# A change to a kernel

A Trainium2 kernel in raw Bass. Each change is traced through the code before it is run; then its result is given, and at the end why.

## The kernel

This version passes the check below. Parts that the changes do not touch are left out, as marked.

~~~python
from contextlib import ExitStack
import concourse.bass as bass
from concourse import mybir
ALU = mybir.AluOpType
ACT = mybir.ActivationFunctionType
AX = mybir.AxisListType
F32 = mybir.dt.float32
F16 = mybir.dt.float16
I32 = mybir.dt.int32
def decoder_layer(nc, stage_out, x, ctx_t, dca_t, w_attn, w_ctx, w_kg2, b_kg2, b_g, b_q, b_kv, b_dca,
                  cols_n, b_o, w_gate, b_gate, w1, w2, out):
    B, L, D = x.shape
    P = 128
    KC = D // P
# ... lines 15 to 21 left out
    BLK = 32
    NBLK = L // BLK
    KTW = [BLK * (i + 1) for i in range(NBLK)]
    KTO = [sum(KTW[:i]) for i in range(NBLK)]
    KTN = sum(KTW)
    E = w_gate.shape[0]
    HID = w1.shape[2]
    N = B * L
# ... lines 30 to 44 left out
    x3_dram = nc.dram_tensor("x3_scratch", (N, D), F32).ap()
# ... lines 46 to 48 left out
    with ExitStack() as ctx:
        def sem(name):
            return ctx.enter_context(nc.semaphore(name))
        def sems(name, n):
            return [sem(f"{name}{i}") for i in range(n)]
# ... lines 54 to 57 left out
        logit_all = keep("logit_all", [P, B * E])
# ... lines 59 to 63 left out
        bgate_sb = keep("bgate_sb", [P, E])
# ... lines 65 to 85 left out
        wgate_sb = sb("wgate_sb", [P, KC, 32])
        lgT = sb("lgT", [P, L])
        sum_e = sb("sum_e", [P, E])
# ... lines 89 to 109 left out
        xn = sb("xn", [P, D])
        xth = sb("xth", [P, KC, L], F16)
        xtl = sb("xtl", [P, KC, L], F16)
        kg1 = sb("kg1", [P, L])
# ... lines 114 to 118 left out
        dk = sb("dk", [P, 2, KTN])
        qeo = [sb(f"qeo{i}", [P, 2 * NBLK, 2, BLK]) for i in range(2)]
        kt = [sb(f"kt{i}", [P, 2, KTN]) for i in range(2)]
# ... lines 122 to 124 left out
        gate = [sb(f"gate{i}", [P, D]) for i in range(2)]
        scm = sb("scm", [P, 4 * 2 * NBLK * 2 * BLK])
# ... lines 127 to 146 left out
        pr = [sb(f"pr{i}", [P, HEADS * L]) for i in range(2)]
        pT = [sb(f"pT{i}", [P, KC, L]) for i in range(KC)]
        ch = sb("ch", [P, KC, L], F16)
# ... lines 150 to 156 stand in the diff
        dca_w = [[flat(pT[0]).bitcast(F16), flat(pT[1]).bitcast(F16)], [xn3[:, :].bitcast(F16), xn2[:, :].bitcast(F16)]]
        dca32 = flat(qT).rearrange("p (k n) -> p k n", k=CC)
# ... lines 159 to 197 left out
        take = fb("take", [P, E, B])
# ... lines 199 to 241 left out
        psum_all = ctx.enter_context(nc.psum_tensor("ps", [P, 4 * 1024], F32))
        psum = [psum_all[:, i * 1024:(i + 1) * 1024] for i in range(4)]
        a0, a1 = psum[0][:, 0:512], psum[0][:, 512:1024]
        b0, b1 = psum[1][:, 0:512], psum[1][:, 512:1024]
# ... lines 246 to 251 stand in the diff
        consts_a1_in, consts_b_in = sem("consts_a1_in"), sem("consts_b_in")
        stage_in = sems("stage_in", NSTAGE)
        cent, cent_done, stage_hi, stage_lo = map(sem, ("cent", "cent_done", "stage_hi", "stage_lo"))
        dca_in, dca_split, dca_ps, dca_out, dca_stored = map(sem, (
            "dca_in", "dca_split", "dca_ps", "dca_out", "dca_stored"))
        pool_const, dve_const = sem("pool_const"), sem("dve_const")
        ctx_in = sems("ctx_in", 2)
        kdca_in, vdca_in = sem("kdca_in"), sems("vdca_in", 2)
        stat, dev = sems("stat", 3), sems("dev", 3)
        hq, hv, hdev = (sems(n, 3) for n in ("hq", "hv", "hdev"))
        xn_r, xt_ps, xth_r, xtl_r = map(sem, ("xn_r", "xt_ps", "xth_r", "xtl_r"))
        kg1_ps, qk_ps, kg2_ps, v_ps, g_ps = map(sem, ("kg1_ps", "qk_ps", "kg2_ps", "v_ps", "g_ps"))
        kg1_r, lsig, sums, dk_r, eq_r, dke_r, qk_r = map(sem, (
            "kg1_r", "lsig", "sums", "dk_r", "eq_r", "dke_r", "qk_r"))
        v_r, gf_r, ge_r, gate_r = map(sem, ("v_r", "gf_r", "ge_r", "gate_r"))
        sc_ps, scm_r = sem("sc_ps"), sem("scm_r")
        oT_ps, oT_r, o_ps, on_r, og_r, ot_ps, oth_r, otl_r, wo_ps, x1_r = map(sem, (
            "oT_ps", "oT_r", "o_ps", "on_r", "og_r", "ot_ps", "oth_r", "otl_r", "wo_ps", "x1_r"))
        cth_r, ctl_r, kv_ps, kv_ev, kb_r, vb_r = map(sem, ("cth_r", "ctl_r", "kv_ps", "kv_ev", "kb_r", "vb_r"))
        kn_r, kT_ps, kT_r = map(sem, ("kn_r", "kT_ps", "kT_r"))
        xn2_r, x2_ps, x2h_r, x2l_r, q_ps, bq_r = map(sem, ("xn2_r", "x2_ps", "x2h_r", "x2l_r", "q_ps", "bq_r"))
        qn_r, qT_ps, qT_r = map(sem, ("qn_r", "qT_ps", "qT_r"))
        xs_ps, shift = sem("xs_ps"), sem("shift")
# ... lines 275 to 281 stand in the diff
        SCT_PS, DIG_PS = 1, 1 + len(SHIFTS)
        idx_r, no_token_st = sem("idx_r"), sem("no_token_st")
        oh_r, list_ps, list_r = sem("oh_r"), sem("list_ps"), sem("list_r")
        w_in = sems("w_in", NST)
        w_hi, w_lo, xg_in = sem("w_hi"), sem("w_lo"), sems("xg_in", CAP // P)
        half_used = sems("half_used", 2)
        xgT_ps, xgh_r, xgl_r = sem("xgT_ps"), sem("xgh_r"), sem("xgl_r")
        h_ps, hg_r, hh_r, hl_r, h_used = map(sem, ("h_ps", "hg_r", "hh_r", "hl_r", "h_used"))
        y_ev, y_st = sem("y_ev"), sem("y_st")
        y_in, comb, out_st = sems("y_in", NG), sem("comb"), sem("out_st")
        slot_put, slot_in, part_in, last_st = map(sem, ("slot_put", "slot_in", "part_in", "last_st"))
        def heads(ap):
            return ap.rearrange("p (h c) -> p h c", c=DV)
        def per_head(ap):
# ... lines 296 to 310 stand in the diff
            for t in range(LAGS):
                if t in first:
                    first[t]()
                body(fixed(t))
            with eng.Fori(LAGS // 2, B // 2) as j:
                for u in range(2):
                    body([(2 * j + (u - k), (u - k) % 2, j + (u - k) // 2) for k in range(LAGS)])
            drain(*[(b, b % 2, b // 2) for b in range(B - LAGS + 1, B)])
        def seq(b):
            return bass.ds(b * D, D)
# ... lines 321 to 374 left out
        def _(sp):
            sp.dma_start(x_all[:, 0:D], x[0]).then_inc(x_in[0], 16)
            def weights(n):
                if n >= NSTAGE:
                    sp.wait_ge(stage_lo, n - NSTAGE + 2)
                sp.dma_start(staged(n), pieces[n][0]).then_inc(stage_in[n % NSTAGE], 16)
            def load_x(n):
                lo, hi = XPARTS[n]
                sp.dma_start(x_all[:, lo * D:hi * D].rearrange("p (b d) -> p b d", d=D),
                             x[lo:hi].rearrange("b p d -> p b d")).then_inc(x_in[n], 16)
# ... lines 385 to 387 left out
            sp.wait_ge(dve_const, 1)
            with nc.allow_non_contiguous_dma(reason="the bias of the decay as a row"):
                for dst, src in consts_a1:
                    sp.dma_start(dst, src).then_inc(consts_a1_in, 16)
# ... lines 392 to 397 left out
            sp.dma_start(dca32, dca_t.rearrange("(k p) n -> p k n", p=P)).then_inc(dca_in, 16)
            load_x(2)
            with nc.allow_non_contiguous_dma(reason="router weights, one column of E per row of D"):
                for dst, src in consts_b:
                    sp.dma_start(dst, src).then_inc(consts_b_in, 16)
            for n in range(NSTAGE, len(pieces)):
                weights(n)
            for t in range(4):
                sp.wait_ge(dca_out, t + 1)
                sp.dma_start(dca_dram[(t // 2) * P:(t // 2 + 1) * P, (t % 2) * D:(t % 2 + 1) * D],
                             dca_o[t]).then_inc(dca_stored, 16)
            sp.wait_ge(dca_stored, 64)
            def k_dca(s):
                b, par, half = s
                after(sp, kT_ps, b, ago=1)
                sp.dma_start(kraw[KEYS:P, :], dca_dram[bass.ds(b * NDCA, NDCA), 0:D]).then_inc(kdca_in, 16)
            def v_dca(s):
                b, par, half = s
                after(sp, pv_ps, b, ago=2)
                sp.dma_start(vx[par][KEYS:P, :], dca_dram[bass.ds(b * NDCA, NDCA), D:2 * D]).then_inc(vdca_in[par], 16)
            def context(s):
                b, par, half = s
                if not isinstance(b, int) or b >= 1:
                    after(sp, ctl_r, b, ago=2)
                    load_ctx(b, par)
            def store_x3(s):
                b, par, half = s
                after(sp, xn3_r, b)
                sp.dma_start(x3_dram[bass.ds(b * P, P), :], xn3[:, :]).then_inc(x3_st, 16)
            def body(s):
                on(s[0], context)
                on(s[1], k_dca)
# ... lines 430 to 448 stand in the diff
                sp.dma_start(staging(e, n).rearrange("p (k n) -> p k n", k=k), src).then_inc(loaded(e, n)[0], 16)
            def load_pieces(e, ns):
                for n in ns:
                    if isinstance(e, int) and e == 0 and n > W_AHEAD[-1]:
                        sp.wait_ge(w_lo, n - W_AHEAD[-1])
                    elif not isinstance(e, int) or e > 0:
                        sp.wait_ge(w_lo, e * W_PIECES + (n + 1 - NST))
                    load_piece(e, n)
            def store_results(e):
                for t in range(CAP // P):
                    sp.wait_ge(y_ev, 4 * e + (t + 1))
                    sp.dma_start(y_dram[bass.ds(e * CAP + t * P, P), :], y_sb[:, t, :]).then_inc(y_st, 16)
# ... lines 461 to 473 left out
            sp.wait_ge(slot_put, 16 * B)
            sp.dma_start(slot_id_w[:, :, :], slot_dram[(E - 1) * CAP:E * CAP, :].rearrange("(t p) c -> p t c", p=P)).then_inc(slot_in, 16)
            load_pieces(E - 1, SECOND_HALF[NST:])
            for g in range(NG):
                n = B // NG
                sp.wait_ge(comb, B + n * (g + 1))
                sp.dma_start(out_rows[g * n * L:(g + 1) * n * L, :].rearrange("(b p) d -> p b d", p=P),
                             x_all[:, g * n * D:(g + 1) * n * D].rearrange("p (b d) -> p b d", d=D)).then_inc(out_st, 16)
            sp.wait_ge(out_st, 16 * NG)
            sp.wait_ge(last_st, 16 * (CAP // P))
        @block.gpsimd
        def _(pool):
# ... lines 486 to 506 left out
            def deviation(s, n):
                b, par, half = s
                after(pool, stat[n], b, nth=3, per=3)
                pool.tensor_tensor(vare[n][:, :], aggr[n][:, 1:2], eps_row[:, n:n + 1], ALU.add).then_inc(dev[n], 1)
# ... lines 511 to 517 left out
            def head_deviation(s, n):
                b, par, half = s
                after(pool, hv[n], b)
                pool.tensor_tensor(hve[n][:, :], hvar[n][:, :], eps_head[:, n, :], ALU.add).then_inc(hdev[n], 1)
# ... lines 522 to 541 left out
            def gate_silu(s):
                b, par, half = s
                after(pool, ge_r, b, nth=3, per=3)
                pool.tensor_tensor(gate[par][:, :], gf[:, :], ge[:, :], ALU.mult).then_inc(gate_r, 1)
            def gated(s):
# ... lines 547 to 549 left out
                pool.tensor_tensor(od[:, :], od[:, :], gate[par][:, :], ALU.mult).then_inc(og_r, 1)
            def k_bias(s):
# ... lines 552 to 554 left out
                pool.tensor_tensor(kraw[:, :], kraw[:, :], bkv_sb[:, 0:D], ALU.add).then_inc(kb_r, 1)
            def v_bias(s):
# ... lines 557 to 559 left out
                pool.tensor_tensor(vx[par][:, :], vx[par][:, :], bkv_sb[:, D:2 * D], ALU.add).then_inc(vb_r, 1)
            def out_bias(s):
                b, par, half = s
                after(pool, xn2_r, b)
                pool.tensor_tensor(x_all[:, seq(b)], x_all[:, seq(b)], bo_sb[:, :], ALU.add).then_inc(xbo_r, 1)
            def probs(s, rnd):
# ... lines 566 to 571 left out
                pool.tensor_tensor(p3[:, :, KEYS:L], p3[:, :, KEYS:L],
                                   rr[:, 1].unsqueeze(2).to_broadcast([P, 8, NDCA]), ALU.mult).then_inc(pr_r[rnd], 1)
# ... lines 574 to 591 left out
            def drain(p, q, r):
# ... lines 593 to 606 left out
                after(pool, xn3_r, q[0], ago=1)
                deviation(q, 2)
                after(pool, xn3_r, r[0], ago=1)
                deviation(r, 2)
            def route_constants():
# ... lines 612 to 623 left out
                                   pattern=[[-(P // E), E], [0, P // E]], channel_multiplier=1).then_inc(route_const, 1)
                pool.wait_ge(route_const, 7)
# ... lines 626 to 632 stand in the diff
            pool.iota(hi_id[:, :], [[1, E * CAP // P]], base=0, channel_multiplier=0, allow_small_or_imprecise_dtypes=True)
            pool.wait_ge(route_const, 9)
            pool.affine_select(out=tri_in[:, :], in_=tri_in[:, :], compare_op=ALU.is_ge, fill=0.0, base=0,
                               pattern=[[1, P]], channel_multiplier=-1).then_inc(route_const, 1)
            def gather(e):
# ... lines 638 to 640 left out
                for t in range(CAP // P):
                    n = e * (CAP // P) + t
                    pool.indirect_dma_start(out=xg32[:, t, :], out_offset=None, in_=x3_dram,
                                            in_offset=bass.IndirectOffsetOnAxis(ap=token_of[:, n:n + 1], axis=0),
                                            bounds_check=N - 1, oob_is_err=False).then_inc(xg_in[t], 16)
            pool.wait_ge(x3_st, 16 * B)
# ... lines 647 to 650 left out
            for b in range(B):
                pool.indirect_dma_start(out=slot_dram, out_offset=bass.IndirectOffsetOnAxis(ap=idx_put[:, b:b + 1], axis=0),
# ... lines 653 to 680 left out
        def _(act):
# ... lines 682 to 690 left out
            def weights_attention():
                act.wait_ge(consts_a1_in, 16 * len(consts_a1))
                act.activation(wkg1h[:, :, 0:DK], KG_STAGE, ACT.Copy, scale=WS).then_inc(stage_hi, 1)
            def second_hi():
                act.wait_ge(dca_in, 16)
                act.activation(dca_h, dca32, ACT.Copy, scale=XS).then_inc(dca_split, 1)
                split_hi(4)
            def second_out():
                for t in range(4):
                    act.wait_ge(dca_ps, t + 1)
                    act.activation(dca_o[t], psum[2 + t // 2][:, (t % 2) * 512:(t % 2 + 1) * 512], ACT.Copy, scale=UN).then_inc(dca_out, 1)
# ... lines 702 to 704 left out
            def take(dst, ps, scale, done):
                act.activation(dst, ps, ACT.Copy, scale=scale).then_inc(done, 1)
            def cols(ps):
                return ps.rearrange("p (k n) -> p k n", k=KC)
# ... lines 709 to 713 left out
            def kg1_out(s):
# ... lines 715 to 717 left out
                act.activation(kg1[:, :], a1[:, 0:L], ACT.Identity, scale=UN, bias=kg_one[:, :]).then_inc(kg1_r, 1)
# ... lines 719 to 722 left out
            def log_sigmoid(s):
                b, par, half = s
                after(act, kg2_ps, b)
                act.activation(zl[:, :], a0[:, 0:QK], ACT.Abs).then_inc(lsig, 1)
# ... lines 727 to 738 left out
            def k_decay(s):
                after(act, dk_r, s[0])
                act.activation(dk[:, :, :], dk[:, :, :], ACT.Exp, scale=1.0 / NORM).then_inc(dke_r, 1)
# ... lines 742 to 775 left out
            def ctx_hi(s):
# ... lines 777 to 779 left out
                act.activation(cth[:, :, :], ctx32[par][:, :, :], ACT.Copy, scale=XS).then_inc(cth_r, 1)
# ... lines 781 to 788 left out
            def k_out(s):
                after(act, kT_ps, s[0])
                act.activation(kT[:, :, 0:KEYS], cols(c0)[:, :, 0:KEYS], ACT.Identity, scale=head_cols[:, 2:3], bias=head_cols[:, 3:4])
                act.activation(kT[:, :, KEYS:L], cols(c0)[:, :, KEYS:L], ACT.Identity, scale=head_cols[:, 4:5], bias=head_cols[:, 5:6]).then_inc(kT_r, 1)
            def x2_hi(s):
                after(act, x2_ps, s[0])
                take(x2h[:, :, :], cols(c0), XS, x2h_r)
            def q_square(s):
                b, par, half = s
                if isinstance(b, int) and b == 0:
# ... lines 799 to 801 left out
            def q_out(s):
                after(act, qT_ps, s[0])
                act.activation(qT[:, :, :], cols(c0), ACT.Identity, scale=head_cols[:, 0:1], bias=head_cols[:, 1:2]).then_inc(qT_r, 1)
# ... lines 805 to 809 left out
            def p_out(s, r):
                after(act, pT_ps, s[0], nth=r + 1, per=4)
                take(pT[r][:, :, :], cols(d0 if r % 2 else d1), 1.0, pT_r)
# ... lines 813 to 829 stand in the diff
                on(s[0], row_norm, 0, xn, xn_r)
                on(s[2], q_square)
                on(s[3], p_out, 0)
                on(s[3], p_out, 1)
                on(s[0], x_hi)
                on(s[1], o_out)
                on(s[3], p_out, 2)
                on(s[3], p_out, 3)
# ... lines 838 to 847 left out
                on(s[1], o_hi)
                on(s[0], k_decay)
# ... lines 850 to 861 stand in the diff
                after(act, hdev[n], s[0], nth=1, per=2)
                act.activation(hrs[n][:, :], hln[n][:, :], ACT.Exp, scale=-0.5).then_inc(hdev[n], 1)
            def drain(p, q, r):
                k_square(q)
                head_deviation(q, 1)
                q_square(q)
                p_out(p, 0)
# ... lines 869 to 916 stand in the diff
            act.activation(ed[:, :], ldiff[:, :], ACT.Exp).then_inc(route_act, 1)
            def split_piece(e, n):
                _, dst, _, k = w_piece(e, n)
                act.wait_ge(*loaded(e, n))
                act.activation(dst, staging(e, n).rearrange("p (k n) -> p k n", k=k), ACT.Copy, scale=WS).then_inc(w_hi, 1)
            def tokens_hi(e):
                for t in range(4):
                    act.wait_ge(xgT_ps, 4 * e + (t + 1))
                    act.activation(xgh[:, :, t * P:(t + 1) * P], cols(psum[t % 2][:, 0:512]),
                                   ACT.Copy, scale=XS).then_inc(xgh_r, 1)
            def gelu(e, f):
                n = e * (2 * FH) + f
                act.wait_ge(h_ps, n + 1)
                if not (isinstance(e, int) and e == 0 and f < 2):
                    act.wait_ge(hl_r, n - 1)
                act.activation(hg[f % 2], psum[f % 2][:, 512:1024], ACT.Gelu, scale=UN).then_inc(hg_r, 1)
            def expert(e, more):
                for f in range(2 * FH):
                    gelu(e, f)
                    if f < FH and f % 2 == 0:
                        if not (isinstance(e, int) and e == 0):
# ... lines 938 to 953 left out
        def _(pe):
# ... lines 955 to 958 left out
            def turn(ps, src, done):
                for c in range(KC):
                    last = nc.tensor.transpose(ps[:, c * P:(c + 1) * P], src[:, c * P:(c + 1) * P], ident[:, :])
                last.then_inc(done, 1)
# ... lines 963 to 1007 left out
            def a1_kg2(s):
# ... lines 1009 to 1014 left out
                last.then_inc(kg2_ps, 1)
# ... lines 1016 to 1021 left out
            def a1_g(s, ks):
# ... lines 1023 to 1026 left out
            def a2_scores(s):
# ... lines 1028 to 1037 left out
                last.then_inc(sc_ps, 1)
            def a2_o(s):
# ... lines 1040 to 1048 left out
                last.then_inc(oT_ps, 1)
# ... lines 1050 to 1089 left out
            def b1_qT(s):
# ... lines 1091 to 1093 left out
                turn(c0, qraw[:, :], qT_ps)
# ... lines 1095 to 1106 left out
            def b2_turn(s, r):
                b, par, half = s
                after(pe, pr_r[r // 2], b)
                if r >= 2:
                    after(pe, pT_r, b, nth=r - 1, per=4)
                elif r == 1:
# ... lines 1113 to 1122 stand in the diff
                    rr, c = 2 * (r // 2) + i % 2, 2 * (r % 2) + i // 2
                    last = nc.tensor.transpose(ps[:, i * L:(i + 1) * L], pg[:, rr * KC + c, :], ident[:, :])
                last.then_inc(pT_ps, 1)
            def b2_pv(s):
# ... lines 1127 to 1129 left out
                for h in range(HEADS):
                    c, rr = h // 4, h % 4
                    last = nc.tensor.matmul(d1[32 * rr:32 * rr + 32, c * L:(c + 1) * L], vx[par][:, h * DV:(h + 1) * DV],
                                            pT[2 * (rr // 2) + c // 2][:, 2 * (c % 2) + rr % 2, :], start=True, stop=True)
                last.then_inc(pv_ps, 1)
            def b2_wo(s):
                b, par, half = s
# ... lines 1137 to 1158 stand in the diff
                on(s[3], b2_turn, 0)
                on(s[3], b2_turn, 1)
                on(s[0], a1_turn)
                on(s[1], a2_o)
                on(s[3], b2_turn, 2)
                on(s[2], b1_kT)
                on(s[3], b2_turn, 3)
# ... lines 1166 to 1173 left out
                on(s[2], b1_scores, 1)
                on(s[1], a2_turn)
# ... lines 1176 to 1187 stand in the diff
                                     same_e[:, :, :].rearrange("p e r -> p (e r)").unsqueeze(1).to_broadcast([P, 4, P]),
                                     start=True, stop=True)
            def drain(p, q, r):
                pe.wait_ge(route_const, 8)
                a2_scores(r)
                b1_q(q)
# ... lines 1194 to 1250 stand in the diff
                    pe.wait_ge(rep_r, b // 4 + 1)
                last = nc.tensor.transpose(psum_all[:, b * P:(b + 1) * P], big[0][:, b * P:(b + 1) * P], ident[:, :])
# ... lines 1253 to 1346 left out
        def _(dve):
# ... lines 1348 to 1358 left out
            dve.tensor_scalar(pair_half[:, 0:1], half_id[:, :], -UN / DK, UN, ALU.mult, ALU.add).then_inc(dve_const, 1)
            dve.memset(psum[1][:, :], 0.0)
            dve.memset(d0, 0.0)
            dve.memset(scm[:, :], 0.0).then_inc(dve_const, 1)
            def low(dst, src, scale, hi):
                return dve.scalar_tensor_tensor(dst, src, scale, hi, ALU.mult, ALU.subtract)
            def centre_heads(ap, sums_ap, n):
                dve.tensor_reduce(sums_ap, ap, AX.X, ALU.add).then_inc(cent, 1)
                dve.wait_ge(cent, 2 * n - 1)
                return dve.scalar_tensor_tensor(ap, sums_ap.unsqueeze(len(sums_ap.shape)).to_broadcast(list(sums_ap.shape) + [DV]),
                                                -1.0 / DV, ap, ALU.mult, ALU.add).then_inc(cent, 1)
# ... lines 1370 to 1407 left out
            def cols(ps):
                return ps.rearrange("p (k n) -> p k n", k=KC)
# ... lines 1410 to 1420 left out
            def head_var(s, n, sq):
                after(dve, hq[n], s[0])
                dve.tensor_reduce(hvar[n][:, :], heads(sq[:, :]), AX.X, ALU.add).then_inc(hv[n], 1)
# ... lines 1424 to 1426 left out
            def a1_stats(s):
                b, par, half = s
                if isinstance(b, int):
                    for n in x_loaded(b):
                        dve.wait_ge(x_in[n], 16)
# ... lines 1432 to 1434 left out
            def a1_low(s):
                after(dve, xth_r, s[0])
                low(xtl[:, :, :], cols(a0), XS, xth[:, :, :]).then_inc(xtl_r, 1)
# ... lines 1438 to 1442 left out
            def a1_sums(s):
                b, par, half = s
                after(dve, lsig, b, nth=3, per=3)
                dve.scalar_tensor_tensor(lsg[:, :], a0[:, 0:QK], 0.0, zl[:, :], ALU.min, ALU.subtract).then_inc(sums, 1)
                after(dve, sums, b, nth=1, per=3)
                dve.tensor_tensor_scan(G[:, :], carry[:, :], lsg[:, :], 0.0, ALU.mult, ALU.add).then_inc(sums, 1)
# ... lines 1449 to 1451 left out
                dve.tensor_tensor(dq[:, :].rearrange("p (n t) -> p n t", t=BLK), G3,
                                  G3[:, :, m:m + 1].to_broadcast([P, 2 * NBLK, BLK]), ALU.subtract).then_inc(sums, 1)
# ... lines 1454 to 1456 left out
            def a1_decayed(s):
# ... lines 1458 to 1470 left out
                last.then_inc(qk_r, 1)
                if first(b, 0):
                    split_low(3)
            def a1_gate(s):
                after(dve, g_ps, s[0])
                dve.scalar_tensor_tensor(gf[:, :], a1, UN, bg_sb[:, :], ALU.mult, ALU.add).then_inc(gf_r, 1)
# ... lines 1477 to 1479 left out
            def a1_gate_floor(s):
                after(dve, gf_r, s[0], nth=1, per=2)
                dve.tensor_scalar(ge[:, :], gf[:, :], GATE_FLOOR, None, ALU.max).then_inc(gf_r, 1)
            def a2_mask(s, part):
                if part == D0_MASK:
                    wait_apart(sc_ps, s[0] + 1)
# ... lines 1486 to 1488 left out
                dve.copy_predicated(groups(scm[:, lo:lo + n * 2 * L]), mask, groups(src)).then_inc(scm_r, 1)
# ... lines 1490 to 1495 left out
            def a2_low(s):
                after(dve, oth_r, s[0])
                low(otl[:, :, :], cols(b0), XS, oth[:, :, :]).then_inc(otl_r, 1)
                if first(s[0], 0):
                    weights_cross()
            def a2_residual(s):
                b, par, half = s
                after(dve, wo_ps, b)
                dve.scalar_tensor_tensor(x_all[:, seq(b)], b1, UN, x_all[:, seq(b)], ALU.mult, ALU.add).then_inc(x1_r, 1)
            def b1_stats(s):
                b, par, half = s
                wait_apart(x1_r, b + 1)
# ... lines 1508 to 1516 left out
            def b1_low(s):
                after(dve, x2h_r, s[0])
                low(x2l[:, :, :], cols(c0), XS, x2h[:, :, :]).then_inc(x2l_r, 1)
# ... lines 1520 to 1545 left out
            def b2_low(s):
                after(dve, ch_r, s[0])
                low(cl[:, :, :], cols(d1), XS, ch[:, :, :]).then_inc(cl_r, 1)
            def b2_residual(s):
                b, par, half = s
                after(dve, xo_ps, b)
                after(dve, xbo_r, b)
                dve.scalar_tensor_tensor(x_all[:, seq(b)], d0, UN, x_all[:, seq(b)], ALU.mult, ALU.add).then_inc(x2_r, 1)
# ... lines 1554 to 1603 left out
            def drain(p, q, r):
# ... lines 1605 to 1623 left out
                b2_residual(p)
# ... lines 1625 to 1635 left out
                refined(r, 2)
                b1_q_norm(r)
# ... lines 1638 to 1647 stand in the diff
                b2_residual(r)
                after(dve, dev[2], r[0], nth=3, per=3, ago=1)
                b2_stats(r)
            pipeline(dve, body, drain, {0: weights_attention})
            step = [0]
            def link(ins):
# ... lines 1654 to 1663 stand in the diff
            flat = lambda t: t[:, :, :, :].rearrange("p b a c -> p b (a c)")
            dve.tensor_tensor(cmp_gt[:, :, :, :], other, mine, ALU.is_gt)
            link(dve.tensor_tensor(cmp_eq[:, :, :, :], other, mine, ALU.is_equal))
            link(dve.tensor_tensor(flat(cmp_eq), flat(cmp_eq), tri_b, ALU.mult))
            link(dve.tensor_tensor(flat(cmp_gt), flat(cmp_gt), flat(cmp_eq), ALU.add))
            link(dve.tensor_reduce(rank[:, :, :], cmp_gt[:, :, :, :], AX.X, ALU.add))
            dve.tensor_scalar(oh[0][:, :, :], rank[:, :, :], 0.0, None, ALU.is_equal)
            dve.tensor_reduce(l1[:, :], lg, AX.X, ALU.max)
            link(dve.tensor_scalar(oh[1][:, :, :], rank[:, :, :], 1.0, None, ALU.is_equal))
            link(dve.tensor_tensor(ohl[:, :, :], oh[1][:, :, :], lg, ALU.mult))
            link(dve.tensor_reduce(l2[:, :], ohl[:, :, :], AX.X, ALU.add))
# ... lines 1675 to 1677 left out
            link(dve.tensor_scalar(den[:, :], ed[:, :], 1.0, None, ALU.add))
            link(dve.reciprocal(p12[:, 0, :], den[:, :]))
            link(dve.tensor_tensor(p12[:, 1, :], p12[:, 0, :], ed[:, :], ALU.mult))
            pk = lambda k: p12[:, k, :].unsqueeze(2).to_broadcast([P, B, E])
# ... lines 1682 to 1705 left out
            dve.tensor_copy(thr_w[:, :], thr[:, :].bitcast(F32).to_broadcast([P, P])).then_inc(cnt_r, 1)
# ... lines 1707 to 1731 left out
            def lo_digits(e):
                if e >= 2:
                    dve.wait_ge(list_ps, e - 1)
                for b in (0, B // 2):
                    dve.tensor_tensor(oh_lo[e % 2][:, b:b + B // 2, :], lo_id[:, :].unsqueeze(1).to_broadcast([P, B // 2, P]),
                                      slot_lo[:, e, b:b + B // 2].unsqueeze(2).to_broadcast([P, B // 2, P]), ALU.is_equal).then_inc(oh_r, 1)
# ... lines 1738 to 1773 left out
            def tokens_low(e):
                for t in range(4):
                    dve.wait_ge(xgh_r, 4 * e + (t + 1))
                    tk = slice(t * P, (t + 1) * P)
                    low(xgl[:, :, tk], cols(psum[t % 2][:, 0:512]), XS, xgh[:, :, tk]).then_inc(xgl_r, 1)
# ... lines 1779 to 1788 left out
            def last_results():
# ... lines 1790 to 1792 left out
                for t in range(CAP // P):
# ... lines 1794 to 1797 left out
                    dve.scalar_tensor_tensor(y_sb[:, t, :], psum[2 + t // 2][:, (t % 2) * 512:(t % 2 + 1) * 512], slot_w[:, t:t + 1],
                                             xg32[:, t, :], ALU.mult, ALU.add).then_inc(y_ev, 1)
# ... lines 1800 to 1839 left out
            def combine(k, b):
# ... lines 1841 to 1843 left out
                dve.scalar_tensor_tensor(x_all[:, b * D:(b + 1) * D], yg[b], wk[:, k, b:b + 1],
                                         x_all[:, b * D:(b + 1) * D], ALU.mult, ALU.add).then_inc(comb, 1)
# ... lines 1846 to 1891 left out
~~~

## The check

Each version is built for the chip and then run in the instruction-level simulator with its race detector on. The run must end, and the outputs must be finite and agree with the reference within bounds. A version can fail by a data race, a semaphore race, a deadlock, NaN or inf, wrong values, a read of memory that it has not written, or a refusal by the build. The simulator fills memory that was never written with NaN and refuses most reads of bytes that still belong to an earlier tile.

## Change 1, to the kernel above

~~~diff
--- before.py
+++ after.py
@@ -150,7 +150,16 @@
         cl = sb("cl", [P, KC, L], F16)
         xn3 = sb("xn3", [P, D])
         x3T = sb("x3T", [P, KC, L])
+        LAGS = 4
         NSTAGE = 5
+        EARLY = B - LAGS + 1
+        ring = [xn[:, :], qeo[0][:, :, :, :].rearrange("p n e t -> p (n e t)"), kt[0][:, :, :].rearrange("p c n -> p (c n)")[:, 0:D],
+                v[0][:, :], gate[0][:, :]] + [scm[:, i * D:(i + 1) * D] for i in range(4)]
+        RING = len(ring)
+        RELOADS = (range(5), range(5, RING), range(RING, EARLY))
+        ROUTED = [*range(9), EARLY, *range(9, EARLY), EARLY + 1, EARLY + 2]
+        rows_T = [x3T[:, :, :].rearrange("p k n -> p (k n)"), dk[:, :, :].rearrange("p c n -> p (c n)")[:, 0:D]]
+        parts_T = [lgT[:, :], kg1[:, :]]
         stage_buf = [pr[0][:, :], pr[1][:, :]] + [x_all[:, 4 * n * D:4 * (n + 1) * D] for n in range(1, 4)]
         def flat(t):
             return t[:, :, :].rearrange("p k n -> p (k n)")
@@ -246,6 +255,7 @@
         c0, c1 = psum[2][:, 0:512], psum[2][:, 512:1024]
         d0, d1 = psum[3][:, 0:512], psum[3][:, 512:1024]
         SCORE_PS = (b0, b1, a0, d0)
+        LOGITS = a1[:, 2 * L:2 * L + B * E]
         D0_MASK, A0_MASK, MASKS = 1, 2, 3
         GATE_FLOOR = -87.0
         x_in = sems("x_in", 4)
@@ -275,7 +285,8 @@
         exp_r, norm, pr_r = (sems(n, 2) for n in ("exp_r", "norm", "pr_r"))
         pT_ps, pT_r, pv_ps = map(sem, ("pT_ps", "pT_r", "pv_ps"))
         xbo_r, ch_r, cl_r, xo_ps, x2_r = map(sem, ("xbo_r", "ch_r", "cl_r", "xo_ps", "x2_r"))
-        xn3_r, x3_ps, x3T_r, lg_r, x3_st = map(sem, ("xn3_r", "x3_ps", "x3T_r", "lg_r", "x3_st"))
+        xn3_r, x3_st = sem("xn3_r"), sem("x3_st")
+        x3_ps, x3T_r, part_ps, part_r, lg_ps = map(sem, ("x3_ps", "x3T_r", "part_ps", "part_r", "lg_ps"))
         route, route_const, rep_r, route_act, cnt_r = map(sem, (
             "route", "route_const", "rep_r", "route_act", "cnt_r"))
         route_ps = sem("route_ps")
@@ -296,15 +307,18 @@
             return ap.unsqueeze(2).to_broadcast([P, HEADS, DV])
         def over_heads(ap):
             return ap.unsqueeze(1).to_broadcast([P, HEADS, DV])
-        LAGS = 4
         def after(eng, signal, b, nth=1, per=1, ago=0):
             if not isinstance(b, int) or b >= ago:
                 eng.wait_ge(signal, per * (b - ago) + nth)
         def first(b, n):
             return isinstance(b, int) and b == n
+        def turn_bank(n):
+            return b1 if n >= 5 and n % 2 else a0
         def on(stage, step, *args):
             if stage:
                 step(stage, *args)
+        def reload_group(b):
+            return [g for g, bs in enumerate(RELOADS) if b in bs][0]
         def pipeline(eng, body, drain, first={}):
             def fixed(t):
                 return [(t - k, (t - k) % 2, (t - k) // 2) if 0 <= t - k < B else None for k in range(LAGS)]
@@ -430,19 +444,40 @@
                 on(s[2], v_dca)
                 on(s[3], store_x3)
             def drain(p, q, r):
+                v_dca(q)
+                sp.wait_ge(xt_ps, B)
+                reload(0)
+                sp.wait_ge(sc_ps, B - 1)
+                reload(1)
+                reload(2)
+                sp.wait_ge(oT_ps, B - 1)
+                reload(3)
+                sp.wait_ge(og_r, B - 1)
+                reload(4)
+                sp.wait_ge(oT_ps, B)
+                for b in range(5, RING):
+                    reload(b)
                 k_dca(r)
-                v_dca(q)
+                for b in (RING, RING + 1):
+                    sp.wait_ge(x3_ps, b - RING + 1)
+                    reload(b)
+                v_dca(r)
+                for b in range(RING + 2, EARLY):
+                    sp.wait_ge(x3_ps, b - RING + 1)
+                    reload(b)
                 store_x3(p)
-                v_dca(r)
                 store_x3(q)
                 store_x3(r)
+            def reload(b):
+                sp.wait_ge(x3_st, 16 * (b + 1))
+                sp.dma_start(ring[b % RING], x3_dram[b * P:(b + 1) * P, :]).then_inc(x_in[reload_group(b)], 16)
             def last_x():
                 sp.wait_ge(stage_lo, len(pieces) + 1)
                 load_x(3)
                 sp.wait_ge(route_const, 2)
                 sp.dma_start(slot_dram[(E - 1) * CAP:E * CAP, :].rearrange("(p t) c -> p t c", p=P), no_token[:, :, :]).then_inc(no_token_st, 16)
             pipeline(sp, body, drain, {3: last_x})
-            sp.wait_ge(lg_r, B)
+            sp.wait_ge(lg_ps, B)
             sp.wait_ge(x3_st, 16 * B)
             def load_piece(e, n):
                 src, _, _, k = w_piece(e, n)
@@ -626,7 +661,7 @@
                 pool.affine_select(out=same_e[:, :, :], in_=same_e[:, :, :], compare_op=ALU.is_gt, fill=0.0, base=P // E,
                                    pattern=[[P // E, E], [0, P // E]], channel_multiplier=-1).then_inc(route_const, 1)
             pipeline(pool, body, drain, {2: route_constants})
-            pool.wait_ge(lg_r, B)
+            pool.wait_ge(lg_ps, B)
             pool.memset(tri_in[:, :], 1.0).then_inc(route_const, 1)
             pool.memset(ones_w[:, :], 1.0)
             pool.iota(lo_id[:, :], [[1, P]], base=0, channel_multiplier=0, allow_small_or_imprecise_dtypes=True)
@@ -813,17 +848,20 @@
             def c_hi(s):
                 after(act, pv_ps, s[0])
                 take(ch[:, :, :], cols(d1), XS, ch_r)
-            def x3_out(s):
-                after(act, x3_ps, s[0], nth=1, per=3)
-                take(x3T[:, :, :], cols(d1), 1.0, x3T_r)
-            def parts_out(s):
-                b, par, half = s
-                after(act, x3_ps, b, nth=2, per=3)
-                take(lgT[:, :], d1[:, 0:L], 1.0, x3T_r)
-            def logits_out(s):
-                b, par, half = s
-                after(act, x3_ps, b, nth=3, per=3)
-                act.activation(logit_all[:, bass.ds(b * E, E)], d1[:, L:L + E], ACT.Copy).then_inc(lg_r, 1)
+            def rows_out(n):
+                act.wait_ge(x3_ps, n + 1)
+                if n >= 2:
+                    act.wait_ge(part_ps, n - 1)
+                elif n == 1:
+                    act.wait_ge(qk_r, B)
+                take(rows_T[n % 2], turn_bank(n), 1.0, x3T_r)
+            def parts_out(n):
+                act.wait_ge(part_ps, n + 1)
+                if n >= 2:
+                    act.wait_ge(lg_ps, n - 1)
+                elif n == 1:
+                    act.wait_ge(kg2_ps, B)
+                take(parts_T[n % 2], a1[:, (n % 2) * L:(n % 2 + 1) * L], 1.0, part_r)
             def body(s):
                 on(s[2], k_square)
                 on(s[1], ramp_hi)
@@ -850,12 +888,9 @@
                 on(s[3], row_norm, 2, xn3, xn3_r)
                 on(s[2], exponents, 1)
                 on(s[1], kv_out)
-                on(s[3], x3_out)
                 on(s[1], row_norm, 1, xn2, xn2_r)
-                on(s[3], parts_out)
                 on(s[0], ctx_hi)
                 on(s[1], x2_hi)
-                on(s[3], logits_out)
             def head_deviation(s, n):
                 after(act, hv[n], s[0])
                 act.activation(hln[n][:, :], hvar[n][:, :], ACT.Ln, bias=eps_head[:, n, 0:1]).then_inc(hdev[n], 1)
@@ -869,48 +904,73 @@
                 head_deviation(q, 2)
                 p_out(p, 1)
                 o_out(r)
+                rows_out(0)
                 p_out(p, 2)
                 k_out(q)
                 p_out(p, 3)
+                parts_out(0)
                 q_out(q)
+                rows_out(1)
                 c_hi(p)
                 o_square(r)
                 head_deviation(r, 0)
                 gate_sigmoid(r)
+                parts_out(1)
+                rows_out(2)
+                parts_out(2)
+                rows_out(3)
                 o_hi(r)
                 exponents(q, 0)
                 exponents(q, 1)
+                parts_out(3)
                 kv_out(r)
                 row_norm(r, 1, xn2, xn2_r)
+                rows_out(4)
                 x2_hi(r)
                 k_square(r)
+                rows_out(5)
                 head_deviation(r, 1)
+                parts_out(4)
                 row_norm(p, 2, xn3, xn3_r)
                 q_square(r)
-                x3_out(p)
+                parts_out(5)
+                rows_out(6)
                 head_deviation(r, 2)
-                parts_out(p)
                 k_out(r)
-                logits_out(p)
+                rows_out(7)
+                parts_out(6)
                 p_out(q, 0)
                 p_out(q, 1)
                 q_out(r)
+                parts_out(7)
+                rows_out(8)
                 p_out(q, 2)
                 p_out(q, 3)
                 c_hi(q)
                 exponents(r, 0)
+                parts_out(8)
+                rows_out(9)
                 exponents(r, 1)
-                for n in range(4):
-                    p_out(r, n)
+                parts_out(9)
+                rows_out(10)
+                rows_out(11)
+                parts_out(10)
+                parts_out(11)
+                rows_out(12)
+                p_out(r, 0)
+                p_out(r, 1)
+                p_out(r, 2)
+                p_out(r, 3)
+                parts_out(12)
+                rows_out(13)
                 c_hi(r)
                 row_norm(q, 2, xn3, xn3_r)
-                x3_out(q)
-                parts_out(q)
-                logits_out(q)
+                parts_out(13)
+                rows_out(14)
+                parts_out(14)
                 row_norm(r, 2, xn3, xn3_r)
-                x3_out(r)
-                parts_out(r)
-                logits_out(r)
+                rows_out(15)
+                parts_out(15)
             nc.scalar.preload_act_table_set("natural_log_exp_and_others")
             pipeline(act, body, drain, {0: weights_attention})
             act.wait_ge(route, ROUTE_DIFF)
@@ -1113,10 +1173,8 @@
                     after(pe, x2_r, b, ago=1)
                     if not isinstance(b, int) or b + 2 < B:
                         after(pe, scm_r, b, nth=D0_MASK, per=MASKS, ago=-2)
-                elif first(b, B - 1):
+                else:
                     after(pe, cl_r, b, ago=1)
-                else:
-                    after(pe, lg_r, b, ago=1)
                 ps = d0 if r % 2 else d1
                 pg = pr[par][:, :].rearrange("p (m n) -> p m n", n=L)
                 for i in range(4):
@@ -1137,22 +1195,37 @@
                 weights(b, 7)
                 after(pe, cl_r, b)
                 rows(d0, ch, cl, C_XO, xo_ps)
-            def b2_x3(s):
-                after(pe, xn3_r, s[0])
-                turn(d1, xn3[:, :], x3_ps)
-            def b2_logits(s):
-                b, par, half = s
-                if isinstance(b, int) and b == 0:
+            def row_turn(n):
+                b = ROUTED[n]
+                if b < EARLY:
+                    g = reload_group(b)
+                    pe.wait_ge(x_in[g], 16 * (1 + len(RELOADS[g])))
+                else:
+                    pe.wait_ge(xn3_r, b + 1)
+                if n == 0:
+                    pe.wait_ge(scm_r, MASKS * (B - 1) + A0_MASK)
+                elif turn_bank(n) is b1 and n == 5:
+                    pe.wait_ge(x1_r, B)
+                else:
+                    pe.wait_ge(x3T_r, n if n < 5 else n - 1)
+                turn(turn_bank(n), ring[b % RING] if b < EARLY else xn3[:, :], x3_ps)
+            def row_parts(n):
+                if n == 0:
                     pe.wait_ge(consts_b_in, 16 * len(consts_b))
-                after(pe, x3T_r, b, nth=1, per=2)
+                    pe.wait_ge(gf_r, 2 * (B - 1) + 1)
+                pe.wait_ge(x3T_r, n + 1)
+                if n >= 2:
+                    pe.wait_ge(part_r, n - 1)
+                x3 = rows_T[n % 2].rearrange("p (k n) -> p k n", k=KC)
                 for k in range(KC):
-                    last = nc.tensor.matmul(d1[32 * k:32 * k + 32, 0:L], wgate_sb[:, k, :], x3T[:, k, :], start=True, stop=True)
-                last.then_inc(x3_ps, 1)
-            def b2_logits_sum(s):
-                if first(s[0], 0):
+                    last = nc.tensor.matmul(a1[32 * k:32 * k + 32, (n % 2) * L:(n % 2 + 1) * L], wgate_sb[:, k, :], x3[:, k, :], start=True, stop=True)
+                last.then_inc(part_ps, 1)
+            def row_logits(n):
+                b = ROUTED[n]
+                if n == 0:
                     pe.wait_ge(pool_const, 7 + KC)
-                after(pe, x3T_r, s[0], nth=2, per=2)
-                nc.tensor.matmul(d1[:, L:L + E], lgT[:, :], sum_e[:, :], start=True, stop=True).then_inc(x3_ps, 1)
+                pe.wait_ge(part_r, n + 1)
+                nc.tensor.matmul(LOGITS[:, b * E:(b + 1) * E], parts_T[n % 2], sum_e[:, :], start=True, stop=True).then_inc(lg_ps, 1)
             def body(s):
                 on(s[1], a2_scores)
                 on(s[2], b1_q)
@@ -1176,12 +1249,8 @@
                 on(s[0], a1_qk)
                 on(s[1], a2_wo)
                 on(s[1], b1_kv)
-                on(s[3], b2_x3)
-                on(s[0], a1_g, range(KC // 2))
-                on(s[3], b2_logits)
-                on(s[0], a1_g, range(KC // 2, KC))
+                on(s[0], a1_g, range(KC))
                 on(s[1], b1_x)
-                on(s[3], b2_logits_sum)
             def keep_busy(ps, n):
                 for i in range(n):
                     nc.tensor.matmul(ps, same_e[:, :, :].rearrange("p e r -> p (e r)"),
@@ -1194,57 +1263,93 @@
                 b2_turn(p, 0)
                 b2_turn(p, 1)
                 a2_o(r)
+                row_turn(0)
                 b1_kT(q)
                 b2_turn(p, 2)
                 b2_turn(p, 3)
+                row_parts(0)
+                row_turn(1)
                 b1_qT(q)
                 a2_o_turn(r)
                 b2_pv(p)
                 b1_scores(q, 0)
+                row_logits(0)
                 b2_wo(p)
-                keep_busy(a0, 12)
+                row_parts(1)
+                row_turn(2)
+                row_logits(1)
+                row_parts(2)
+                row_turn(3)
+                keep_busy(b0, 2)
                 a2_turn(r)
                 b1_scores(q, 1)
                 a2_wo(r)
+                row_parts(3)
+                row_logits(2)
                 b1_kv(r)
-                keep_busy(a0, 5)
+                row_turn(4)
+                row_logits(3)
+                keep_busy(b0, 1)
                 b1_x(r)
-                keep_busy(a0, 4)
+                row_parts(4)
+                row_turn(5)
                 b1_q(r)
-                b2_x3(p)
+                row_logits(4)
+                row_parts(5)
+                row_turn(6)
                 b1_kT(r)
-                b2_logits(p)
-                keep_busy(a0, 2)
-                b2_logits_sum(p)
-                keep_busy(a0, 2)
+                row_parts(6)
+                row_logits(5)
+                row_turn(7)
                 b2_turn(q, 0)
                 b2_turn(q, 1)
                 b1_qT(r)
-                keep_busy(a0, 3)
+                row_parts(7)
+                row_logits(6)
                 b1_scores(r, 0)
+                row_turn(8)
                 b2_turn(q, 2)
                 b2_turn(q, 3)
-                keep_busy(a0, 3)
+                row_logits(7)
                 b2_pv(q)
                 b1_scores(r, 1)
+                row_parts(8)
+                row_turn(9)
                 b2_wo(q)
-                keep_busy(a0, 22)
-                for n in range(4):
-                    b2_turn(r, n)
-                keep_busy(a0, 2)
+                row_logits(8)
+                row_parts(9)
+                row_turn(10)
+                row_turn(11)
+                row_logits(9)
+                row_parts(10)
+                row_turn(12)
+                row_parts(11)
+                row_logits(10)
+                row_logits(11)
+                b2_turn(r, 0)
+                b2_turn(r, 1)
+                b2_turn(r, 2)
+                row_parts(12)
+                b2_turn(r, 3)
+                row_turn(13)
+                row_logits(12)
                 b2_pv(r)
-                keep_busy(a0, 5)
+                row_parts(13)
+                keep_busy(b0, 4)
                 b2_wo(r)
-                b2_x3(q)
-                keep_busy(a0, 2)
-                b2_logits(q)
-                b2_logits_sum(q)
-                keep_busy(a0, 6)
-                b2_x3(r)
-                keep_busy(a0, 2)
-                b2_logits(r)
-                b2_logits_sum(r)
-                keep_busy(a0, 18)
+                row_logits(13)
+                row_turn(14)
+                keep_busy(b0, 2)
+                row_parts(14)
+                keep_busy(b0, 1)
+                row_logits(14)
+                keep_busy(b0, 6)
+                row_turn(15)
+                keep_busy(b0, 2)
+                row_parts(15)
+                keep_busy(b0, 1)
+                row_logits(15)
+                keep_busy(b0, 18)
             pipeline(pe, body, drain)
             for b in range(B):
                 if b % 4 == 0:
@@ -1638,10 +1743,10 @@
                 b1_softmax(r, 0)
                 b2_low(q)
                 b1_softmax(r, 1)
-                b2_residual(q)
                 b1_sums(r, 0)
                 b1_sums(r, 1)
                 last_probs(r)
+                b2_residual(q)
                 after(dve, dev[2], q[0], nth=3, per=3, ago=1)
                 b2_stats(q)
                 b2_low(r)
@@ -1654,10 +1759,10 @@
                 step[0] += 1
                 ins.then_inc(route, 1)
                 dve.wait_ge(route, step[0])
-            dve.wait_ge(lg_r, B)
+            dve.wait_ge(lg_ps, B)
             dve.wait_ge(route_const, 8)
             lg = logit_all[:, :].rearrange("p (b e) -> p b e", e=E)
-            link(dve.tensor_tensor(lg, lg, bgate_sb[:, :].unsqueeze(1).to_broadcast([P, B, E]), ALU.add))
+            link(dve.tensor_tensor(lg, LOGITS.rearrange("p (b e) -> p b e", e=E), bgate_sb[:, :].unsqueeze(1).to_broadcast([P, B, E]), ALU.add))
             mine = lg.unsqueeze(3).to_broadcast([P, B, E, E])
             other = lg.unsqueeze(2).to_broadcast([P, B, E, E])
             tri_b = tri4[:, :, :].rearrange("p a c -> p (a c)").unsqueeze(1).to_broadcast([P, B, E * E])
~~~

### Trace

**Step 1. Hunks in order.**
- Constants: LAGS moves up. Adds EARLY, `ring`, RELOADS, ROUTED, `rows_T` (x3T, dk) and `parts_T` (lgT, kg1).
- `LOGITS` is a slice of bank a1.
- lg_r goes; part_ps, part_r and lg_ps arrive.
- Helpers `turn_bank` and `reload_group`.
- SP drain: reloads of x3_dram rows into `ring`, counted on x_in[0..2]; SP then waits on lg_ps.
- Pool waits on lg_ps.
- ACT: x3_out, parts_out and logits_out leave the body; rows_out and parts_out enter the drain.
- PE: b2_turn waits on cl_r; row_turn, row_parts and row_logits replace b2_x3 and the logits; keep_busy moves to b0.
- DVE: b2_residual(q) moves later; the gate add reads LOGITS.

**Step 2. Sizes and order.** rows_out runs to 15, so B=16, EARLY=13 and RING=9. RELOADS are 0-4, 5-8 and 9-12. ROUTED is 0-8, 13, 9-12, 14, 15: sixteen entries, each batch once. With D=512 and L=128: qeo is 8·2·32=512, kt and dk are 2·320=640 cut to 512, and scm is 2048, four rows. LOGITS ends at 256+16E, which is 384 for E=8 and inside a1 for E up to 16. The value of E, `w_gate.shape[0]`, is not printed.

**Step 3. Can a reload overwrite live data?** Here p=13, q=14, r=15. Slot 0 (xn) waits `xt_ps, B`, its last transpose. qeo[0] and kt[0] belong to even batches, the last being 14; `sc_ps, B - 1` = 15 covers its scores. v[0] waits oT_ps 15 and gate[0] waits og_r 15, each covering batch 14. scm waits `oT_ps, B`, the last a2_o. Reloads 9 to 12 reuse slots 0 to 3 after x3_ps 1 to 4, and rows 0 to 3 are turns 0 to 3. Every old reader is closed.

**Step 4. Does a reload read rows already stored?** Body stores reach b=12, and `sp.wait_ge(x3_st, 16 * (b + 1))` precedes each reload. The skill's DMA page warns about several DMAs sharing one semaphore. In the drain the early stores were all issued before v_dca(q), but a partial sum from two stores would need store b+1 to be in flight beside store b. Both read the single xn3, and row_norm's guard for that buffer is in left-out lines. On the reading side, row_turn waits for whole groups: x_in[0] 16·6=96, x_in[1] and x_in[2] 16·5=80. Each had 16 from its first load, so these are full totals that no partial set of increments can meet.

**Step 5. Turn banks.** a0 last held scores of r. Turn 0 waits scm_r 3·15+2=47, the a0 mask. Turns 1 to 4 wait x3T_r n, so the preceding a0 copy is done. Turn 5 takes b1 and waits `x1_r, B`, the last residual read of b1. Turn 6 (a0) waits x3T_r 5, rows 0-4 copied; turn 7 (b1) waits 6; turn 15 waits 14, covering copy 13 on b1. Each turn writes a bank whose reader has finished.

**Step 6. SBUF double buffers.** rows_out(n) overwrites rows_T[n%2] after part_ps n-1, so row_parts(n-2) is complete. rows_out(1) into dk waits qk_r 16, a1_decayed's last increment. parts_out(n) waits lg_ps n-1 in the same way; parts_out(1) into kg1 waits kg2_ps 16. For xn3, turn 9 reads batch 13, and ACT's rows_out(9), waiting x3_ps 10, precedes row_norm(q). Turn 14 and row_norm(r) repeat this through rows_out(14).

**Step 7. Bank a1.** row_parts(0) waits gf_r 2·15+1=31, after a1_gate read a1. Later parts alternate 128-column halves, and row_parts(n) waits part_r n-1, so a half is not rewritten before its copy. Is the whole bank held apart? PE issues row_parts(3) and then row_logits(2), which waits only part_r 3; parts_out(3) may read a1 meanwhile. More sharply, ACT runs rows_out(11) and then parts_out(10), while row_parts(11) waits x3T_r 12 and part_r 10. PE may therefore write columns 128:256 while ACT reads 0:128. The PSUM page says a TensorE write beside a ScalarE read of one bank and quadrant collides on silicon even at disjoint columns. The bytes are disjoint, so no value is replaced in an address-level sense. Whether the check counts accesses at bank granularity cannot be read from the printed lines. This remains an open risk.

**Step 8. b2_turn and the moved residual.** `ps = d0 if r % 2 else d1`: r=1 writes d0 under x2_r, and r=0 writes d1 under the `else`. With x3 gone from d1, its previous readers are c_hi and then b2_low, and cl_r follows both. Batch 0 skips by ago=1. b2_residual(q) now follows last_probs(r); b2_turn(r, 1) still waits x2_r for q.

**Step 9. Does the interleaving deadlock?**
- First trips: row_turn(1) needs rows_out(0), which follows o_out(r), fed by a2_o(r) before it on PE. rows_out(1) follows q_out(q), and b1_qT(q) needs only earlier work. row_logits(1) needs parts_out(1) after o_square(r), whose o_turn was issued earlier.
- Middle: row_logits(3) needs parts_out(3) after exponents(q, 1); b1_scores(q, 1) is already issued. row_logits(5) needs parts_out(5) after row_norm(p, 2) and q_square(r); b2_wo(p) and b1_q(r) precede. parts_out(7) follows q_out(r), and b1_qT(r) precedes row_parts(7).
- exponents(r, 1) follows rows_out(9); turn 9 needs xn3_r 14, from p alone. Then last_probs(r) and b2_residual(q) free b2_turn(r, 1).
- Last: DVE's b2_low(r) needs c_hi(r), which precedes row_norm(q, 2)'s successors on ACT. Turn 15 waits xn3_r 16 after b2_wo(r).
- SP: k_dca(r) now follows reloads 5-8, none of which depends on k of r; of the row turns, reload(9) needs only turn 0.

No cycle appears.

**Step 10. keep_busy on b0.** The first call precedes a2_turn(r). Masks of b0 finished before a2_o(r). Which bank a2_o and a2_o_turn use is left out. Later calls follow a2_wo(r), after a2_low's read of b0.

**Step 11. Routing entry.** `dve.wait_ge(lg_ps, B)` precedes the add, which has one PSUM input and one SBUF input, legal on VectorE. All sixteen column groups are written by row_logits. Each matmul is start and stop, so clearing the bank's written bits harms no sum, since bits and not data are cleared. Every printed lg_r wait has become lg_ps, so later reuse of buffers starts after the final row_logits.

**Step 12. Forecast.** Data, counts and waits close. The riskiest new access is the half-bank sharing of a1: `pe.wait_ge(part_r, n - 1)` closes it by bytes but not by bank, which leaves B as the main alternative. The second is the ring reload, closed by `sp.wait_ge(oT_ps, B)` and its neighbours. A pass is expected, with real doubt over the bank.

Verdict before the run: it passes the check (chance of passing: 60 in 100).

### Result

The version failed with a data race.

~~~text
PsumBankConflict: PSUM bank conflict (core 0): Activation READ(ps) and the earlier PE WRITE(ps) both use PSUM bank 1, partitions 0-31, and nothing orders them: the earlier instruction is PE instruction #4000 and engine Activation is only synchronized with PE instructions through #3999.
Prior Instruction I-3863 :  PE Matmult wait:S[part_r]>=3 out=[dt.float32@ps_set+776:[[4096, 128], [1, 4]]] in=[dt.float32@sum_e_set:[[4, 128], [1, 4]], dt.float32@lgT_set:[[128, 128], [1, 128]]] start_tensor_calc=True stop_tensor_calc=True tile_size=(128, 128) tile_position=(0, 0)  update:S[lg_ps]++1
Current Instruction I-1684 : ACT Activation wait:S[lg_ps]>=2 out=[dt.float32@kg1_set:[[128, 128], [1, 128]]] in=[dt.float32@ps_set+640:[[4096, 128], [1, 128]], 0, 1, 0] func=ActivationFunctionType.Copy  update:S[part_r]++1
~~~

## Trying a fix

Step 7 found it: `lg_ps>=2` marks `parts_out(3)` reading +640; `part_r>=3` marks `row_logits(2)` writing +776, PE #4000, in bank 1, unordered. Each `row_logits(n - 1)` must precede `row_parts(n)`, whose `part_ps` increment then orders both; pairs 6/5, 7/6 and 11/10 slip alike.

~~~diff
--- before.py
+++ after.py
@@ -1285,6 +1285,6 @@
                 b1_scores(q, 1)
                 a2_wo(r)
+                row_logits(2)
                 row_parts(3)
-                row_logits(2)
                 b1_kv(r)
                 row_turn(4)
@@ -1299,12 +1299,12 @@
                 row_turn(6)
                 b1_kT(r)
+                row_logits(5)
                 row_parts(6)
-                row_logits(5)
                 row_turn(7)
                 b2_turn(q, 0)
                 b2_turn(q, 1)
                 b1_qT(r)
+                row_logits(6)
                 row_parts(7)
-                row_logits(6)
                 b1_scores(r, 0)
                 row_turn(8)
@@ -1324,6 +1324,6 @@
                 row_parts(10)
                 row_turn(12)
+                row_logits(10)
                 row_parts(11)
-                row_logits(10)
                 row_logits(11)
                 b2_turn(r, 0)
~~~

Bank a1 now sees `row_parts(n)`, `parts_out(n)`, `row_logits(n)`, then `row_parts(n + 1)`, held by `part_ps` and `part_r`. No count changes. The advanced logits need only copies 2, 5, 6 and 10, none of which waits on the part matmul it overtakes, so no cycle is added. Remaining risk: bank sharing on b0, whose a2 readers are partly in left-out lines, or another late drain hazard that the early stop hid. Chance of passing: 83 in 100.

The patched version passed the check.

The pass confirms the reordering; it was not run on a chip. It cures the fault. No run tested a swap alone, and "pairs 6/5, 7/6 and 11/10 slip alike" is false for 6/5: `row_turn(7)` followed `row_logits(5)`, and `rows_out(7)` waits for it before `parts_out(6)`, so that swap was not needed. Given up: `row_parts(7)` and `row_parts(11)` issuing before the preceding copy ends, which was itself unordered in the bank, so work on a1's two halves no longer overlaps.

## Why change 1 failed

The rule is in the message and on the Trainium skill's PSUM page: a TensorE write and a ScalarE read in one bank and quadrant collide even at disjoint columns, with error 1004 and mostly wrong read data. A chip would be harmed whenever the two overlap. Before change 1 the stages were serial in d1: the logits waited `after(pe, x3T_r, s[0], nth=2, per=2)`, and in the steady state `b2_turn` waited `lg_r`.

The trace in hindsight. Step 7 reached the exact pair, then left the case open because bank counting "cannot be read from the printed lines". The check as printed fails a version by a data race, and the page cited in that step says disjoint columns collide. Step 12 ranked this certain lack of order below a pass, although it saw that the wait closes the access "by bytes but not by bank". The wait it quotes is in `row_parts`, not in the `row_logits` of the message, and its "Data, counts and waits close" is false.

Step 7's second pair, `row_parts(11)` against `parts_out(10)`, is a real gap too: `rows_out(11)` lets PE go before that copy. The patched version closes it, with `row_logits(10)` now before `row_parts(11)`.

Step 11 is also wrong that every printed `lg_r` wait became `lg_ps`: the one in `b2_turn` gave way to `cl_r`. Step 2 left E open; the message's addresses give 4.

To carry over. When a change lets two of TensorE, ScalarE and VectorE share one PSUM bank, check that each access by one is ordered with every access by the other to the same 32-partition quadrant of that bank, whatever columns they use; accesses to different quadrants do not collide. Look for the matmul issued just after the one whose semaphore the copy waits on.
